# A change to a kernel

A Trainium2 kernel in raw Bass. Each change is traced through the code before it is run; then its result is given, and at the end why.

## The inputs

The reference program's inputs, by name, type and shape:

~~~text
L0_attn_x: float32 [2, 1024, 512]
L0_attn_w_qkv: float32 [512, 768]
L0_attn_w_o: float32 [512, 512]
L0_ffn_W_up: float32 [512, 512]
L0_ffn_gate_w: float32 [4, 512]
L0_ffn_expert_bias: float32 [4]
L0_ffn_lora_A: float32 [4, 8, 512]
L0_ffn_lora_B: float32 [4, 512, 8]
L1_attn_Wq: float32 [512, 512]
L1_attn_Wk: float32 [128, 512]
L1_attn_Wv: float32 [128, 512]
L1_attn_Wo: float32 [512, 512]
L1_ffn_gate_q: int32 [1792, 512]
L1_ffn_gate_absmax: float32 [14336]
L1_ffn_up_q: int32 [1792, 512]
L1_ffn_up_absmax: float32 [14336]
L1_ffn_down_q: int32 [512, 1792]
L1_ffn_down_absmax: float32 [14336]
~~~

## The kernel

This version passes the check below. Parts that the changes do not touch are left out, as marked.

~~~python
from contextlib import ExitStack
import concourse.bass as bass
from concourse import mybir
F32 = mybir.dt.float32
BF16 = mybir.dt.bfloat16
I32 = mybir.dt.int32
ALU = mybir.AluOpType
ACT = mybir.ActivationFunctionType
AX = mybir.AxisListType
P = 128
T = 2048
D = 512
KC = D // P
NT = T // P
SEQ = 1024
NB = SEQ // P
H, KV, HD = 32, 8, 16
HALF = HD // 2
QK = (H + KV) * HD
QKV = QK + KV * HD
RB = QK // P
NE, NR = 4, 8
M = 1792
# ... lines 24 to 26 left out
WAVES = 32
NEG = -1.0e30
TAKEN = -3.0e38
NTILE = 2 * NB
SCOL = [P * j * (j + 1) // 2 for j in range(NB + 1)]
# ... lines 32 to 34 left out
CREDIT = 64
# ... lines 36 to 49 left out
CHUNKS = max_chunks()
# ... lines 51 to 60 left out
GROUP_BUFFERS = 4
# ... lines 62 to 64 left out
FAR = 1000.0
def kernel_program(nc, poly, x, wqkv0, wo0, wup, gate_lora, expert_bias, lora_b, wqkv1, wo1,
                   gate_q, gate_am, up_q, up_am, down_q, down_am,
                   rope_cos, rope_sin, ident, causal, quantile, kappa, out):
    qkT = [nc.dram_tensor(f"qkT_{l}", [3, 2, QK, SEQ], BF16, kind="Internal").ap() for l in (0, 1)]
# ... lines 70 to 75 left out
    ctx = ExitStack()
    with ctx:
        sems = {}
        def sem(name):
            if name not in sems:
                sems[name] = ctx.enter_context(nc.semaphore(name))
            return sems[name]
        def sb(c, name, shape, dt=F32):
            return c.enter_context(nc.sbuf_tensor(name, shape, dt))
        resid = sb(ctx, "resid", [P, NT, D])
        identf = sb(ctx, "identf", [P, P])
# ... lines 87 to 92 stand in the diff
        def credit_dma(eng, *names):
            for n in names:
                eng.sem_inc(sem(n), ONE_DMA)
        def credit(eng, l, *names):
            for n in names:
                eng.sem_inc(sem(f"{n}_{l}"), CREDIT)
# ... lines 99 to 113 left out
        def project_buffers(c, l):
            b = {}
            for k in range(2):
# ... lines 117 to 123 left out
                b["rs", k] = sb(c, f"rs{l}{k}", [P, 1])
                b["r", k] = sb(c, f"r{l}{k}", [P, QK])
                b["parts", k] = sb(c, f"parts{l}{k}", [P, 3, RB, P], BF16)
                b["v", k] = sb(c, f"v{l}{k}", [P, KV * HD])
                b["zm", k] = sb(c, f"zm{l}{k}", [P, NE * NR])
                b["zT", k] = sb(c, f"zT{l}{k}", [NE * NR, P])
            for n in range(4):
                b["t", n] = sb(c, f"rope_t{l}{n}", [P, H + KV, HALF])
            b["d1"] = sb(c, f"d1{l}", [P, RB, P])
            b["wqkv"] = sb(c, f"wqkv{l}", [P, KC, QKV])
# ... lines 134 to 139 stand in the diff
                b["lb"] = sb(c, "lb", [NE * NR, D])
                b["bias"] = sb(c, "bias", [P, NE])
                b["rank"] = sb(c, "rank", [P, NE])
# ... lines 143 to 147 left out
        QKV_PS = banks[:, 0:2, :].rearrange("p a n -> p (a n)")
        UP_PS = banks[:, 2, :]
        TX_PS = banks[:, 3, :].rearrange("p (c n) -> p c n", c=KC)
# ... lines 151 to 156 stand in the diff
            return (i - k) * 8 * N_STORES[l]
        def project_sync(eng, l, b, wqkv):
            def s(n):
# ... lines 160 to 172 left out
            for dst, src in loads:
                eng.dma_start(dst, src).then_inc(s("weights_in"), 16)
            def body(i, pos, seq, k, last):
                eng.wait_ge(sem(f"parts_ready_{l}"), CREDIT + i + 1)
                stand_alone(eng)
                for part in range(3):
                    dst = qkT[l][part, seq].rearrange("(c p) t -> p c t", p=P)
                    eng.dma_start(dst[:, :, bass.ts(pos, P)], b["parts", k][:, part]).then_inc(s(f"stored{k}"), 16)
# ... lines 181 to 185 left out
                eng.dma_start(v_d[l][seq][bass.ts(pos, P), :], b["v", k][:, :]).then_inc(s(f"stored{k}"), 16)
                if l == 1:
                    eng.dma_start(xT_d[:, :, bass.ts(i, P)], b["xT", k][:, :, :]).then_inc(s(f"stored{k}"), 16)
                elif not (isinstance(i, int)):
                    eng.wait_ge(sem("x_used_0"), CREDIT + i + 1)
                    stand_alone(eng)
                    eng.dma_start(b["xin", k][:, :], x[bass.ts(i + 2, P), :]).then_inc(s(f"x_in{k}"), 16)
# ... lines 193 to 195 left out
        def project_tensor(pe, l, b):
            def transpose_x(i, k):
                pe.wait_ge(sem(f"xn_ready_{l}"), CREDIT + i + 1)
# ... lines 199 to 205 stand in the diff
                pe.wait_ge(sem(f"xT_ready_{l}"), CREDIT + i + 1)
                pe.wait_ge(sem(f"qkv_free_{l}"), CREDIT + i)
                for lo, hi in ((0, 512), (512, QKV)):
                    for c in range(KC):
                        mm = nc.tensor.matmul(QKV_PS[:, lo:hi], b["xT", k][:, c, :], b["wqkv"][:, c, lo:hi],
                                              start=(c == 0), stop=(c == KC - 1))
                mm.then_inc(sem(f"qkv_done_{l}"), 1)
                if l == 0:
# ... lines 214 to 217 left out
                    for c in range(KC):
                        mm = nc.tensor.matmul(GL_PS, b["xT", k][:, c, :], b["gl"][:, c, :],
                                              start=(c == 0), stop=(c == KC - 1))
                    mm.then_inc(sem("gl_done_0"), 1)
                if not last:
                    transpose_x(i + 1, 1 - k)
                pe.wait_ge(sem(f"r_ready_{l}"), CREDIT + i + 1)
                pe.wait_ge(sem(f"tr_free_{l}"), CREDIT + i)
# ... lines 226 to 231 stand in the diff
                    pe.wait_ge(sem("zT_ready_0"), CREDIT + i + 1)
                    nc.tensor.matmul(UP_PS, b["zT", k][:, :], b["lb"][:, :], start=False,
                                     stop=True).then_inc(sem("up_done_0"), 1)
            over_tiles(pe, body)
        def project_scalar(act, l, b):
            def head(i, k):
                act.wait_ge(sem(f"var_ready_{l}"), CREDIT + i + 1)
                nc.scalar.activation(b["sd", k][:, :], b["mv", k][:, 1:2], ACT.Sqrt,
                                     bias=b["eps"][:, :]).then_inc(sem(f"sd_ready_{l}"), 1)
# ... lines 241 to 247 stand in the diff
            def body(i, pos, seq, k, last):
                if not last:
                    head(i + 1, 1 - k)
                    act.wait_ge(sem(f"qkv_done_{l}" if l else "gl_done_0"), CREDIT + i)
                    if l:
                        act.wait_ge(sem(f"stored{1 - k}_1"), ONE_DMA + slot_stores(l, i + 1, 1 - k))
                    copy_x(i + 1, 1 - k)
# ... lines 255 to 260 stand in the diff
            over_tiles(act, body)
        def project_vector(v, l, b):
            dve = nc.vector
            credit(v, l, "var_ready", "xn_ready", "qkv_free", "r_ready", "zm_ready", "tr_free",
# ... lines 265 to 267 left out
                for e in range(NE):
                    dve.memset(b["rank"][:, e:e + 1], float(NE - e))
            v.drain().then_inc(sem(f"consts_ready_{l}"), 1)
# ... lines 271 to 276 stand in the diff
                    src = b["xin", k][:, :]
                    v.wait_ge(sem(f"x_in{k}_0"), (i - k) * 8 + 16)
                else:
# ... lines 280 to 285 left out
                dve.reciprocal(b["rs", k][:, :], b["sd", k][:, :])
                v.drain()
                v.wait_ge(sem(f"x_transposed_{l}"), CREDIT + i - 1)
                dve.tensor_scalar(b["xn", k][:, :], src, b["mv", k][:, 0:1], b["rs", k][:, :],
                                  ALU.subtract, ALU.mult).then_inc(sem(f"xn_ready_{l}"), 1)
            norm(0, 0)
            def body(i, pos, seq, k, last):
# ... lines 293 to 312 left out
                if l == 0:
# ... lines 314 to 327 left out
                    dve.tensor_tensor(b["zm", k][:, :].rearrange("p (e r) -> p e r", e=NE),
                                      GL_PS[:, NE:].rearrange("p (e r) -> p e r", e=NE),
                                      b["oh"][:, :].rearrange("p (e a) -> p e a", a=1).to_broadcast([P, NE, NR]),
                                      ALU.mult).then_inc(sem("zm_ready_0"), 1)
# ... lines 332 to 334 left out
                dve.tensor_copy(b["parts", k][:, 1], b["d1"][:, :, :])
                v.drain()
                dve.tensor_tensor(b["parts", k][:, 2], b["d1"][:, :, :], b["parts", k][:, 1], ALU.subtract)
# ... lines 338 to 370 left out
        def dequantise_gate_up(pool, b):
            nc.gpsimd.memset(b["token"][:, :], 0.0)
            pool.drain()
            def load(m, c, u):
                q_d, am_d = ((gate_q, gate_am), (up_q, up_am))[m]
                k, cols = u % 2, slice(u * DQ, (u + 1) * DQ)
                pool.dma_start(b["q", k][:, :], q_d[bass.ts(c, P), cols]).then_inc(sem(f"dq_moved{k}"), 16)
                for h in range(2):
                    pool.dma_start(b["am", k][64 * h:64 * h + 64, :],
                                   am_d[bass.ds(c * 2 + h, 1), cols].to_broadcast([64, DQ])).then_inc(sem(f"dq_moved{k}"), 16)
            def tile(m, c, u, following):
# ... lines 382 to 386 left out
                dequantise(pool, nc.gpsimd, b["q", k][:, :], b["am", k][:, :], b["res", k][:, :],
                           b["sign"][:, :], b["mag"][:, :], b["acc"][:, :])
                pool.dma_start(w_d[m][bass.ds(c, 1), :, cols].rearrange("a p n -> (a p) n"),
                               b["res", k][:, :]).then_inc(sem(f"dq_moved{k}"), 16)
            load(0, 0, 0)
            for m in range(2):
                with pool.Fori(0, KC - 1) as c:
                    for u in range(4):
                        tile(m, c, u, (m, c, u + 1) if u < 3 else (m, c + 1, 0))
                for u in range(4):
# ... lines 397 to 403 stand in the diff
        SIGNS = 3 * NTEST + NB - 1
        OPENING = 2 * NTILE
        TILES = NTEST + NTILE
        WINDOW_AT = [4 + 9 * q // NTEST for q in range(NTEST)]
        STORES_AT = {NSTEP - 3: range(0, 4), NSTEP - 2: range(4, 10), NSTEP - 1: range(10, NTILE)}
# ... lines 409 to 412 left out
        def pair_buffers(c):
# ... lines 414 to 418 left out
            for k in range(2):
                b["V", k] = sb(c, f"V{k}", [P, NB, 32])
                b["NM", k] = sb(c, f"NM{k}", [P, 2, SEQ], BF16)
                b["O", k] = sb(c, f"O{k}", [P, NB, 2 * HD])
                b["OT", k] = sb(c, f"OT{k}", [P, P])
                b["rs", k] = sb(c, f"rs{k}", [P, 2, 2])
                b["parts", k] = sb(c, f"mparts{k}", [P, 4, 2, 3], BF16)
                b["rest", k] = sb(c, f"rest{k}", [P, 2, 4])
                b["turned", k] = sb(c, f"turned{k}", [6, 4 * P], BF16)
                b["S", k] = sb(c, f"S{k}", [P, 2, SCOL[NB]])
                for n in STATE:
                    b[n, k] = sb(c, f"{n}{k}", [P, 2, NB])
# ... lines 431 to 444 stand in the diff
            b["Y"] = sb(c, "Y", [P, SEQ])
            b["ones"] = sb(c, "ones", [P, P], BF16)
            b["far_below"] = sb(c, "far_below", [P, P], BF16)
# ... lines 448 to 450 left out
            b["after"] = sb(c, "after", [P, 2, NB, 8])
            b["settled"] = sb(c, "settled", [P, 2, NB])
            b["open"] = sb(c, "open", [P, 32])
            b["openT"] = sb(c, "openT", [P, 32])
            b["row"] = sb(c, "row", [P, 1])
# ... lines 456 to 461 stand in the diff
        def score_ps(x):
            return banks[:, 2 * (x % 2):2 * (x % 2) + 2, :].rearrange("p a n -> p (a n)")
        def score_T(s):
            return banks[:, 4 + s % 2, :].rearrange("p (h q) -> p h q", h=2)
        def window_tile(w, last):
            return OPENING + w * TILES - (NTILE if last else 0)
        def store_tile(w):
            return OPENING + w * TILES + NTEST
# ... lines 470 to 478 left out
        def pair_sync(eng, b):
            def load(w):
# ... lines 481 to 483 left out
                for part in range(3):
# ... lines 485 to 487 left out
                    for rep in range(3 if part < 2 else 2):
                        at = (3 * part + rep) * HD
                        eng.dma_start(b["Q", k][at:at + HD, :, :], qr).then_inc(sem(f"qk_in{k}_1"), 16)
                        at = (part + 3 * rep) * HD
                        eng.dma_start(b["K", k][at:at + HD, :], kr).then_inc(sem(f"qk_in{k}_1"), 16)
            def load_v(w):
# ... lines 494 to 497 left out
                eng.dma_start(b["V", k][:, :, 0:HD], vr[:, :, g * HD:(g + 1) * HD]).then_inc(sem(f"v_in{k}_1"), 16)
# ... lines 499 to 509 left out
            eng.dma_start(b["quant"][:, :], quantile).then_inc(sem("tables_in"), 16)
            eng.dma_start(b["kappa"][:, :], kappa).then_inc(sem("tables_in"), 16)
# ... lines 512 to 526 left out
            for k in range(2):
                eng.wait_ge(sem(f"o_out{k}_1"), ONE_DMA + 16 * WAVES // 2)
        def pair_tensor(pe, b):
            def products(x, r, j, k, lacking):
                ps = score_ps(x)
                for lo in range(0, width(j), 512):
                    hi = min(lo + 512, width(j))
                    diagonal = hi == width(j)
                    mm = nc.tensor.matmul(ps[:, lo:hi], b["Q", k][:, r, j * P:(j + 1) * P], b["K", k][:, lo:hi],
                                          start=True, stop=not (diagonal or lacking is not None))
                    if diagonal:
                        mm = nc.tensor.matmul(ps[:, j * P:(j + 1) * P], identb[:, :], causalb[:, :],
                                              start=False, stop=lacking is None)
                    if lacking is not None:
                        mm = nc.tensor.matmul(ps[:, lo:hi], b["far_below"][:, :], lacking[:, lo:hi], start=False, stop=True)
                return mm
            def stored_scores(n, w, k, first):
# ... lines 544 to 546 left out
                pe.wait_ge(sem("s_used_1"), CREDIT + first + (n - 1))
                products(n, r, j, k, None).then_inc(sem("s_done_1"), 1)
            def below(q, w, k, first):
                r, j = TESTED[q]
                pe.wait_ge(sem("s_used_1"), CREDIT + first + (q - 1))
                pe.wait_ge(sem("y_ready_1"), CREDIT + w * NTEST + (q + 1))
                products(q, r, j, k, b["y", q % 3]).then_inc(sem("s_done_1"), 1)
            def turn_max(half, w, outs):
# ... lines 555 to 557 left out
                for j in range(4):
                    mm = nc.tensor.matmul(banks[0:6, 7, j * P:(j + 1) * P], b["parts", half][:, j, :, :].rearrange("p r a -> p (r a)"),
                                          identb[:, :], start=True, stop=True)
                mm.then_inc(sem("max_in_psum_1"), 1)
            def scores(s, w, k):
                p, c = STEPS[s]
                q0, wide = columns(s)
                if c == 0:
                    pe.wait_ge(sem("mask_ready_1"), CREDIT + w * NTILE + 4 * (p + 1))
# ... lines 567 to 570 left out
                nc.tensor.matmul(out[:, :, 0:wide], b["ones"][0:3, :], b["NM", k % 2][0:3, :, q0:q0 + wide], start=True, stop=False)
                nc.tensor.matmul(out[:, :, 0:wide], b["K", k][:, c * P:(c + 1) * P], b["Q", k][:, :, q0:q0 + wide],
                                 start=False, stop=False)
                for r in range(2):
                    for j in range(q0 // P, 2 * p + 2):
                        at = j * P - q0
                        x = SCOL[j] + c * P
                        mm = nc.tensor.matmul(out[:, r, at:at + P], b["M"][:, r, x:x + P], identb[:, :],
                                              start=False, stop=(r == 1 and j == 2 * p + 1))
                mm.then_inc(sem("st_done_1"), 1)
            def values(s, w, k):
# ... lines 582 to 588 left out
                for j in range(q0 // P, 2 * p + 2):
                    for r in range(2):
                        g, at = 2 * (j - 2 * p) + r, j * P - q0
                        mm = nc.tensor.matmul(PAIR_OT[32 * g:32 * g + 32, :], b["V", k % 2][:, c, :],
                                              b["PT", slot(s)][:, r, at:at + P], start=(c == 0), stop=(c == j))
                mm.then_inc(sem("av_done_1"), 1)
            def rows(p, w, turned):
# ... lines 596 to 598 left out
                nc.tensor.transpose(PAIR_TURN, b["OT", p % 2][:, :], identf[:, :]).then_inc(sem("rows_done_1"), 1)
            def turn(w, k, before, here, following, ahead):
                b4 = (k - 1) % PAIR_BUFFERS
                for i in range(NSTEP):
# ... lines 603 to 617 left out
                    if ahead and i in STORES_AT:
                        for n in STORES_AT[i]:
                            stored_scores(n, w + 2, (k + 2) % PAIR_BUFFERS, store_tile(w))
                if before:
# ... lines 622 to 642 stand in the diff
                    else:
                        act.wait_ge(sem("t4_ready_1"), CREDIT + w * 2 + 1)
                act.wait_ge(sem("signed_1"), CREDIT + w * SIGNS + (m - 1))
                x = SCOL[j]
                nc.scalar.activation(b["junk", (m + k) % 2][:, 0:width(j)], b["S", k % 2][:, r, x:x + width(j)], ACT.Sign,
                                     bias=b["probe", k % 2][:, r, 0, j:j + 1], scale=-1.0,
                                     accum_out=b["cnt", k % 2][:, r, j:j + 1]).then_inc(sem("signed_1"), 1)
# ... lines 650 to 655 left out
            def copy_max(half, w, k):
# ... lines 657 to 659 left out
                nc.scalar.activation(b["turned", half][:, :], banks[0:6, 7, :], ACT.Copy).then_inc(sem("max_turned_1"), 1)
            def copy_out(p, w):
                act.wait_ge(sem("av_done_1"), CREDIT + w * NSTEP + LAST_STEP[p] + 1)
                act.wait_ge(sem("rows_done_1"), CREDIT + w * 4 + (p - 1))
                nc.scalar.activation(b["OT", p % 2][:, :], PAIR_OT, ACT.Copy).then_inc(sem("ot_copied_1"), 1)
            def turn(w, k, before, here, following, ahead):
                nxt = (k + 1) % PAIR_BUFFERS
                for s in range(NSTEP + 1):
                    if s < NSTEP:
                        if before:
                            exp(s, w - 1)
                            if s - 1 in LAST_STEP:
                                copy_out(LAST_STEP.index(s - 1), w - 1)
                        if here and s - 3 in TURN_AT:
# ... lines 674 to 696 stand in the diff
            probe, ends = b["probe", k][:, rs, :, 1:NB], b["ends", k][:, rs, :, :, 1:NB]
            flag, move, gap = b[f"{tmp}flag"][:, rs, :, 1:NB], b[f"{tmp}move"][:, rs, :, :, 1:NB], b[f"{tmp}gap"][:, rs, :, 1:NB]
            heads = rs.stop - rs.start
            value = probe[:, :, 1, :]
            ts(flag[:, :, 0, :], value, -FROZEN, None, ALU.is_gt)
            ts(flag[:, :, 1, :], value, FROZEN, None, ALU.is_lt)
            for end in range(2):
                tt(move[:, :, end], probe, ends[:, :, end], ALU.subtract)
# ... lines 705 to 725 left out
        def load_down(pool, b, c, k):
            cols = slice(k * D // 2, (k + 1) * D // 2)
            pool.dma_start(b["q"][:, :], down_q[bass.ts(c, P), cols]).then_inc(sem("dw_moved"), 16)
# ... lines 729 to 732 left out
        def dequantise_down(pool, b, c, k, part):
            e = nc.gpsimd
            q, am, res, sign, mag, acc = (b[n][:, :] for n in ("q", "am", "res", "sign", "mag", "acc"))
            if part == 0:
                pool.wait_ge(sem("dw_moved"), (c * 2 + k) * 64 + 48)
                e.tensor_tensor(b["token"][:, :], b["token"][:, :], b["token"][:, :], ALU.mult)
                centre(pool, e, q, sign, mag)
# ... lines 740 to 743 left out
            else:
                rescale(pool, e, am, res, sign, acc)
                pool.dma_start(wd_d[bass.ds(c, 1), :, k * D // 2:(k + 1) * D // 2].rearrange("a p n -> (a p) n"),
                               res).then_inc(sem("dw_moved"), 16)
# ... lines 748 to 754 stand in the diff
            pool.drain()
# ... lines 756 to 780 stand in the diff
                        pool.wait_ge(sem("signed_1"), CREDIT + w * SIGNS + rnd * NTEST + (r + 1) * (NB - 1))
                        stand_alone(pool)
                        g.tensor_tensor(b["probe", k][:, r, 1, 1:NB], b["excess"][:, r, 1:NB], b["cnt", k][:, r, 1:NB],
                                        ALU.subtract)
                        pool.drain()
                        bracket(pool, g, b, "p", k, slice(r, r + 1))
                        if rnd < 2:
# ... lines 788 to 801 left out
        def pair_vector(v, b):
            dve = nc.vector
            def store_scores(n, w, k, first):
                j, r = divmod(n, 2)
                x = SCOL[j]
                v.wait_ge(sem("s_done_1"), CREDIT + first + (n + 1))
                dve.tensor_scalar(b["S", k % 2][:, r, x:x + width(j)], score_ps(n)[:, 0:width(j)], 1.0, None, ALU.mult,
                                  ALU.max, accum_out=b["max", k % 2][:, r, j:j + 1]).then_inc(sem("s_used_1"), 1)
# ... lines 810 to 823 left out
            def normalise(p, w, k):
# ... lines 825 to 830 left out
                dve.tensor_tensor(b["O", k % 2][:, 2 * p:2 * p + 2, :].rearrange("p j (r d) -> p j r d", r=2), turned[:, :, :, 0:HD],
                                  b["rs", p % 2][:, :, :].rearrange("p j (r o) -> p j r o", o=1).to_broadcast([P, 2, 2, HD]),
                                  ALU.mult).then_inc(sem("o_normal_1"), 1)
            def window(w, k, first, between):
                for n in range(NTEST + 2):
# ... lines 836 to 838 left out
                    if n < NTEST:
                        r, j = TESTED[n]
                        dve.tensor_scalar(b["y", n % 3][:, 0:width(j)], b["S", k % 2][:, r, SCOL[j]:SCOL[j] + width(j)],
                                          b["probe", k % 2][:, r, 0, j:j + 1], None, ALU.is_ge, ALU.add,
                                          accum_out=b["cnt", k % 2][:, r, j:j + 1]).then_inc(sem("y_ready_1"), 1)
                    if n >= 2:
                        q = n - 2
                        r, j = TESTED[q]
                        v.wait_ge(sem("s_done_1"), CREDIT + first + (q + 1))
                        v.sem_inc(sem("below_seen"), 1)
                        dve.max(b["top8"][:, r, j, :], score_ps(q)[:, 0:width(j)]).then_inc(sem("s_used_1"), 1)
                v.drain()
            def choose(k):
                cnt, t = b["cnt", k][:, :, 1:NB], b["probe", k][:, :, 0, 1:NB]
                u1, u2, u3, u4 = (b[f"v{n}"][:, :, 1:NB] for n in range(1, 5))
# ... lines 854 to 872 left out
                    dve.tensor_reduce(b["theta"][:, r, 1:NB], pick[:, r, 1:NB, :], AX.X, ALU.add)
                v.drain()
                dve.tensor_tensor(b["theta"][:, :, 1:NB], b["theta"][:, :, 1:NB], u2, ALU.add)
                v.drain()
                for r in range(2):
                    dve.tensor_tensor(after[:, r, 1:NB, :], top[:, r, 1:NB, :], each(b["theta"][:, r, 1:NB]), ALU.is_ge)
                v.drain()
                for r in range(2):
                    dve.tensor_reduce(b["v4"][:, r, 1:NB], after[:, r, 1:NB, :], AX.X, ALU.add)
# ... lines 882 to 920 left out
            def count4(w, k):
                v.wait_ge(sem("t4_ready_1"), CREDIT + w * 2 + 2)
                for j in range(1, NB):
                    if j % 3 == 1 and j > 1:
                        v.drain()
                    dve.tensor_scalar(b["y", j % 3][:, 0:width(j)], b["S", k][:, 1, SCOL[j]:SCOL[j] + width(j)],
                                      b["probe", k][:, 1, 0, j:j + 1], None, ALU.is_ge, ALU.add,
                                      accum_out=b["cnt", k][:, 1, j:j + 1])
                v.drain()
                v.wait_ge(sem("signed_1"), CREDIT + (w + 1) * SIGNS)
                dve.tensor_tensor(b["probe", k][:, 0, 1, 1:NB], b["excess"][:, 0, 1:NB], b["cnt", k][:, 0, 1:NB], ALU.subtract)
                dve.tensor_scalar(b["probe", k][:, 1, 1, 1:NB], b["cnt", k][:, 1, 1:NB], 2.0, -2.0 * TARGET, ALU.mult, ALU.add)
                v.drain()
                bracket(v, dve, b, "v", k, slice(0, 2))
            def mask(n, w, k):
# ... lines 936 to 939 left out
                dve.tensor_scalar(b["M"][:, r, x:x + width(j)], b["S", k][:, r, x:x + width(j)], b["theta"][:, r, j:j + 1], NEG,
                                  ALU.is_lt, ALU.mult).then_inc(sem("mask_ready_1"), 1)
            def turn(w, k, before, here, following, ahead):
# ... lines 943 to 951 left out
                if here:
# ... lines 953 to 955 left out
                    for n in range(NTILE):
# ... lines 957 to 959 left out
                        if ahead and n > 0:
                            v.wait_ge(sem("mask_ready_1"), CREDIT + w * NTILE + n)
                            store_scores(n - 1, w + 2, two, store_tile(w))
                    if ahead:
                        v.wait_ge(sem("mask_ready_1"), CREDIT + w * NTILE + NTILE)
# ... lines 965 to 969 left out
            credit(v, "h", "parts_ready")
            for e in range(8):
                dve.memset(b["iota8"][:, e:e + 1], float(e))
            dve.memset(b["theta"][:, :, :], NEG / 10)
            dve.memset(b["open"][:, :], 0.0)
            dve.memset(b["ones"][:, :], 1.0)
            dve.tensor_scalar(b["far_below"][:, :], identf[:, :], NEG, None, ALU.mult)
            for k in range(2):
                dve.memset(b["V", k][:, :, HD:32], 0.0)
# ... lines 979 to 985 stand in the diff
            v.drain()
            over_turns(v, turn)
# ... lines 988 to 1003 left out
                b["rs", k] = sb(c, f"grs{k}", [P, 2, 4])
                b["parts", k] = sb(c, f"gparts{k}", [P, 4, 4, 3], BF16)
# ... lines 1006 to 1011 left out
            b["ones"] = sb(c, "gones", [P, P], BF16)
            return b
        OT_BANK = banks[:, 6, 0:2 * P]
        TURN_BANK = banks[:, 7, 0:2 * P]
# ... lines 1016 to 1022 left out
        def group_sync(eng, b):
            def load(u):
                k, seq, g = u % GROUP_BUFFERS, u // KV, u % KV
# ... lines 1026 to 1028 left out
                for part in range(3):
# ... lines 1030 to 1032 left out
                    for rep in range(3 if part < 2 else 2):
                        at = (3 * part + rep) * HD
                        eng.dma_start(b["Q", k][at:at + HD, :, :], qr).then_inc(sem(f"qk_in{k}_0"), 16)
                        at = (part + 3 * rep) * HD
                        eng.dma_start(b["K", k][at:at + HD, :], kr).then_inc(sem(f"qk_in{k}_0"), 16)
            def load_v(u):
                k, seq, g = u % 2, u // KV, u % KV
# ... lines 1040 to 1042 left out
                eng.dma_start(b["V", k][:, :, 0:HD], vr[:, :, g * HD:(g + 1) * HD]).then_inc(sem(f"v_in{k}_0"), 16)
# ... lines 1044 to 1074 left out
        def group_tensor(pe, b):
            def chunk(n, k, u):
                j, lo, wide, heads = (CHUNKS[0] + CHUNKS[1])[n]
# ... lines 1078 to 1081 left out
                for i, h in enumerate(heads):
                    at = i * wide
                    mm = nc.tensor.matmul(max_bank(n)[:, at:at + wide], b["Q", k][:, h, j * P:(j + 1) * P],
                                          b["K", k][:, lo:lo + wide], start=True, stop=not diagonal)
                    if diagonal:
                        mm = nc.tensor.matmul(max_bank(n)[:, at + wide - P:at + wide], identb[:, :], causalb[:, :],
                                              start=False, stop=True)
                mm.then_inc(sem("s_done_0"), 1)
            def turn_max(half, u, outs):
# ... lines 1091 to 1093 left out
                for j in range(4):
                    mm = nc.tensor.matmul(banks[0:12, 7, j * P:(j + 1) * P], b["parts", half][:, j, :, :].rearrange("p h a -> p (h a)"),
                                          identb[:, :], start=True, stop=True)
                mm.then_inc(sem("max_in_psum_0"), 1)
            def scores(s, k, u):
# ... lines 1099 to 1108 left out
                    nc.tensor.matmul(out[a], b["ones"][32 * a:32 * a + 3, :], b["NM", k % 2][32 * a:32 * a + 3, :, q0:q0 + wide],
                                     start=True, stop=False)
                for a in range(2):
                    mm = nc.tensor.matmul(out[a], b["K", k][:, c * P:(c + 1) * P], b["Q", k][:, 2 * a:2 * a + 2, q0:q0 + wide],
                                          start=False, stop=(c < 2 * p))
                if c >= 2 * p:
                    for a in range(2):
                        mm = nc.tensor.matmul(out[a][:, :, 0:P], causalb[:, :],
                                              identb[:, :].rearrange("p (o q) -> p o q", o=1).to_broadcast([P, 2, P]),
                                              start=False, stop=True)
                mm.then_inc(sem("st_done_0"), 1)
            def values(s, k, u):
# ... lines 1121 to 1127 left out
                for h in range(4):
                    mm = nc.tensor.matmul(OT_BANK[32 * h:32 * h + 32, 2 * P - wide:2 * P], b["V", k % 2][:, c, :],
                                          b["PT", slot(s)][:, h, 0:wide], start=(c == 0), stop=(c == 2 * p + 1))
                mm.then_inc(sem("av_done_0"), 1)
            def rows(p, u, turned):
# ... lines 1133 to 1135 left out
                for a in range(2):
                    mm = nc.tensor.transpose(TURN_BANK[:, a * P:(a + 1) * P], b["OT", p % 2][:, a * P:(a + 1) * P], identf[:, :])
                mm.then_inc(sem("rows_done_0"), 1)
# ... lines 1139 to 1176 left out
        def group_scalar(act, b):
# ... lines 1178 to 1184 left out
            def copy_max(half, k, u):
                act.wait_ge(sem("max_in_psum_0"), CREDIT + 2 * u + half + 1)
                act.wait_ge(sem(f"nm_in{half}{1 - k % 2}_0"), (u + k % 2) * 32)
                nc.scalar.activation(b["turned", half][:, :], banks[0:12, 7, :], ACT.Copy).then_inc(sem("max_turned_0"), 1)
            def copy_out(p, u):
                act.wait_ge(sem("av_done_0"), CREDIT + u * NSTEP + LAST_STEP[p] + 1)
                act.wait_ge(sem("rows_done_0"), CREDIT + u * 4 + (p - 1))
                nc.scalar.activation(b["OT", p % 2][:, :], OT_BANK, ACT.Copy).then_inc(sem("ot_copied_0"), 1)
# ... lines 1193 to 1204 left out
            for half in range(2):
                act.wait_ge(sem("max_in_psum_0"), CREDIT + half + 1)
                nc.scalar.activation(b["turned", half][:, :], banks[0:12, 7, :], ACT.Copy).then_inc(sem("max_turned_0"), 1)
            exp(0, 0, 0)
            over_units(act, unit)
        def group_vector(v, b):
            dve = nc.vector
            def largest(n, u):
                j, lo, wide, heads = (CHUNKS[0] + CHUNKS[1])[n]
                v.wait_ge(sem("s_done_0"), CREDIT + u * NCHUNK + (n + 1))
                first, last = heads[0], heads[-1] + 1
                dst = b["more"][:, first:last, j - 4:j - 3] if lo else b["max"][:, first:last, j:j + 1]
                src = max_bank(n)[:, 0:wide * len(heads)].rearrange("p (h n) -> p h n", n=wide)
                dve.tensor_reduce(dst, src, AX.X, ALU.max).then_inc(sem("max_done_0"), 1)
# ... lines 1219 to 1235 left out
            def normalise(p, k, u):
# ... lines 1237 to 1242 left out
                dve.tensor_tensor(b["O", k % 2][:, 2 * p:2 * p + 2, :].rearrange("p j (h d) -> p j h d", h=4), turned[:, :, :, 0:HD],
                                  b["rs", p % 2][:, :, :].rearrange("p j (h o) -> p j h o", o=1).to_broadcast([P, 2, 4, HD]),
                                  ALU.mult).then_inc(sem("o_normal_0"), 1)
# ... lines 1246 to 1280 left out
        def output_sync(eng, l, b, wo):
# ... lines 1282 to 1289 left out
            def store(i, k):
                if l == 1:
                    eng.wait_ge(sem("y_added_1"), CREDIT + i + 1)
                    stand_alone(eng)
                    eng.dma_start(out[bass.ts(i, P), :], b["res", k][:, :]).then_inc(sem(f"out{k}"), 16)
# ... lines 1295 to 1313 left out
        def output_tensor(pe, l, b):
            def turn(i, k):
                pe.wait_ge(sem(f"o_in{k}_{l}"), (i - k) * 8 + 16)
                pe.wait_ge(sem(f"oT_ready_{l}"), CREDIT + i - 1)
                for c in range(KC):
                    mm = nc.tensor.transpose(ot_bank(k)[:, c, :], b["o", k][:, c * P:(c + 1) * P], identf[:, :])
                mm.then_inc(sem(f"o_turned_{l}"), 1)
# ... lines 1321 to 1323 left out
            def body(i, pos, seq, k, last):
# ... lines 1325 to 1328 left out
                for c in range(KC):
                    mm = nc.tensor.matmul(banks[:, 2 + k, :], b["oT", k][:, c, :], b["wo"][:, c, :],
                                          start=(c == 0), stop=(c == KC - 1))
                mm.then_inc(sem(f"y_done_{l}"), 1)
            over_tiles(pe, body)
        def output_scalar(act, l, b):
            credit(act, l, "oT_ready")
            def body(i, pos, seq, k, last):
                act.wait_ge(sem(f"o_turned_{l}"), CREDIT + i + 1)
                act.wait_ge(sem(f"y_done_{l}"), CREDIT + i - 1)
                nc.scalar.activation(b["oT", k][:, :, :], ot_bank(k), ACT.Copy).then_inc(sem(f"oT_ready_{l}"), 1)
            over_tiles(act, body)
        def output_vector(v, l, b):
            credit(v, l, "y_added")
            def body(i, pos, seq, k, last):
# ... lines 1344 to 1346 left out
                dst = b["res", k][:, :] if l else token_tile(i)
# ... lines 1348 to 1374 left out
        def ffn_tensor(pe, b):
            credit(pe, "f", "gu_done", "down_done")
            with pe.Fori(0, TB // 2) as t:
                for k in range(2):
                    tb = t * 2 + k
                    pe.wait_ge(sem(f"ffx_in{k}"), t * 16 + 16)
                    for m in range(MC):
                        pe.wait_ge(sem(f"w_in{m // 2}"), 16 * 2)
                        pe.wait_ge(sem("h_ready_f"), CREDIT + tb * MC + (m - 1))
                        for u in range(2):
                            for c in range(KC):
                                mm = nc.tensor.matmul(banks[:, 2 * u + m % 2, :], b["w"][:, u, c, m * P:(m + 1) * P],
                                                      b["x", k][:, c, :], start=(c == 0), stop=(c == KC - 1))
                        mm.then_inc(sem("gu_done_f"), 1)
                    pe.wait_ge(sem("wd_in"), 16)
                    pe.wait_ge(sem("h_ready_f"), CREDIT + (tb + 1) * MC)
                    for a in range(TW // P):
                        pe.wait_ge(sem("down_added_f"), CREDIT + tb * (TW // P) + (a - 3))
                        for m in range(MC):
                            mm = nc.tensor.matmul(banks[:, 4 + a, :], b["h"][:, m, a * P:(a + 1) * P], b["wd"][:, m, :],
                                                  start=(m == 0), stop=(m == MC - 1))
                        mm.then_inc(sem("down_done_f"), 1)
        def ffn_scalar(act, b):
            credit(act, "f", "sil_ready")
            with act.Fori(0, TB) as tb:
                for m in range(MC):
                    act.wait_ge(sem("gu_done_f"), CREDIT + tb * MC + (m + 1))
                    act.wait_ge(sem("h_ready_f"), CREDIT + tb * MC + (m - 1))
                    nc.scalar.activation(b["sil", m % 2][:, :], banks[:, m % 2, :], ACT.Silu).then_inc(sem("sil_ready_f"), 1)
# ... lines 1404 to 1519 left out
def shape_constants():
# ... lines 1521 to 1534 left out
    quantile, kappa = np.zeros((P, NB), np.float32), np.zeros((P, NB), np.float32)
# ... lines 1536 to 1579 left out
~~~

## The check

Each version is built for the chip and then run in the instruction-level simulator with its race detector on. The run must end, and the outputs must be finite and agree with the reference within bounds. A version can fail by a data race, a semaphore race, a deadlock, NaN or inf, wrong values, a read of memory that it has not written, or a refusal by the build. The simulator fills memory that was never written with NaN and refuses most reads of bytes that still belong to an earlier tile. The race detector takes semaphore waits and drains, with what follows from them, as order. Queue order serves between TensorE's matmuls and transposes, except in the row-tile case below; on another engine it does not order a compute instruction's write after an earlier compute instruction's read, whatever the distance. It also counts as data races, when nothing orders them, two engines on one PSUM bank and 32-partition quadrant, reads included; two matmuls from different row tiles of one tiling mode into one bank and quadrant; and two Pool instructions in which different Q7 cores both read or both write the same 16 partitions, the cores being counted from each operand's start partition. A wait on an engine's compute instruction covers its earlier compute instructions. Most reads of SBUF or PSUM bytes last written under another tensor's name are refused, padding included.

## Change 1, to the kernel above

~~~diff
--- before.py
+++ after.py
@@ -87,6 +87,10 @@
         identb = sb(ctx, "identb", [P, P], BF16)
         causalf = sb(ctx, "causalf", [P, P])
         causalb = sb(ctx, "causalb", [P, P], BF16)
+        norms = sb(ctx, "norms", [P, 2, H, NB])
+        key_norms = sb(ctx, "key_norms", [P, 2, NB])
+        by_head_f = sb(ctx, "by_head_f", [P, P // HD])
+        by_head = sb(ctx, "by_head", [P, P // HD], BF16)
         banks = ctx.enter_context(nc.psum_tensor("banks", [P, 8, 512], F32))
         def stand_alone(eng):
             eng.wait_ge(sem("started"), 1)
@@ -134,6 +138,9 @@
             b["cos"] = sb(c, f"cos{l}", [P, NB, HALF])
             b["sin"] = sb(c, f"sin{l}", [P, NB, HALF])
             b["eps"] = sb(c, f"eps{l}", [P, 1])
+            if l == 1:
+                for k in range(2):
+                    b["sq", k] = sb(c, f"sq{k}", [P, RB, P], BF16)
             if l == 0:
                 b["wup"] = sb(c, "wup", [P, KC, D])
                 b["gl"] = sb(c, "gl", [P, KC, NE + NE * NR])
@@ -151,6 +158,7 @@
         TR_PS = banks[:, 4:6, :].rearrange("p a n -> p (a n)")[:, 0:QK].rearrange("p (c n) -> p c n", c=RB)
         GL_PS = banks[:, 6, 0:NE + NE * NR]
         ZT_PS = banks[0:NE * NR, 7, 0:P]
+        NORM_PS = banks[:, 6, 0:H]
         N_WEIGHTS = [9, 3]
         N_STORES = [4, 5]
         def slot_stores(l, i, k):
@@ -199,7 +207,7 @@
                 for c in range(KC):
                     mm = nc.tensor.transpose(TX_PS[:, c, :], b["xn", k][:, c * P:(c + 1) * P], identf[:, :])
                 mm.then_inc(sem(f"x_transposed_{l}"), 1)
-            credit(pe, l, "x_transposed", "qkv_done", "gl_done", "r_transposed", "z_transposed", "up_done")
+            credit(pe, l, "x_transposed", "qkv_done", "gl_done", "r_transposed", "z_transposed", "up_done", "norms_done")
             pe.wait_ge(sem(f"weights_in_{l}"), 16 * N_WEIGHTS[l])
             transpose_x(0, 0)
             def body(i, pos, seq, k, last):
@@ -226,6 +234,12 @@
                 for c in range(RB):
                     mm = nc.tensor.transpose(TR_PS[:, c, :], b["r", k][:, c * P:(c + 1) * P], identf[:, :])
                 mm.then_inc(sem(f"r_transposed_{l}"), 1)
+                if l == 1:
+                    pe.wait_ge(sem("squared_1"), CREDIT + i + 1)
+                    pe.wait_ge(sem("norms_kept_1"), CREDIT + i)
+                    for c in range(RB - 1):
+                        mm = nc.tensor.matmul(NORM_PS[:, c * 8:c * 8 + 8], b["sq", k][:, c, :], by_head[:, :], start=True, stop=True)
+                    mm.then_inc(sem("norms_done_1"), 1)
                 if l == 0:
                     pe.wait_ge(sem("zm_ready_0"), CREDIT + i + 1)
                     nc.tensor.transpose(ZT_PS, b["zm", k][:, :], identf[:, :]).then_inc(sem("z_transposed_0"), 1)
@@ -241,7 +255,7 @@
             def copy_x(i, k):
                 act.wait_ge(sem(f"x_transposed_{l}"), CREDIT + i + 1)
                 nc.scalar.activation(b["xT", k][:, :, :], TX_PS, ACT.Copy).then_inc(sem(f"xT_ready_{l}"), 1)
-            credit(act, l, "sd_ready", "xT_ready", "part1_ready", "zT_ready")
+            credit(act, l, "sd_ready", "xT_ready", "part1_ready", "zT_ready", "squared", "norms_kept")
             act.wait_ge(sem(f"consts_ready_{l}"), 1)
             head(0, 0)
             copy_x(0, 0)
@@ -255,6 +269,15 @@
                 act.wait_ge(sem(f"r_transposed_{l}"), CREDIT + i + 1)
                 act.wait_ge(sem(f"stored{k}_{l}"), ONE_DMA + slot_stores(l, i, k))
                 nc.scalar.activation(b["parts", k][:, 0], TR_PS, ACT.Copy).then_inc(sem(f"part1_ready_{l}"), 1)
+                if l == 1:
+                    act.wait_ge(sem("part1_ready_1"), CREDIT + i + 1)
+                    act.wait_ge(sem("norms_done_1"), CREDIT + i - 1)
+                    nc.scalar.activation(b["sq", k][:, 0:RB - 1], b["parts", k][:, 0, 0:RB - 1], ACT.Square)
+                    nc.scalar.activation(b["sq", k][:, RB - 1], b["parts", k][:, 0, RB - 1], ACT.Square,
+                                         accum_out=key_norms[:, seq, bass.ds(pos, 1)]).then_inc(sem("squared_1"), 1)
+                    act.wait_ge(sem("norms_done_1"), CREDIT + i + 1)
+                    nc.scalar.activation(norms[:, seq, :, bass.ds(pos, 1)].rearrange("p h a -> p (h a)"), NORM_PS,
+                                         ACT.Copy).then_inc(sem("norms_kept_1"), 1)
                 if l == 0:
                     act.wait_ge(sem("z_transposed_0"), CREDIT + i + 1)
                     nc.scalar.activation(b["zT", k][:, :], ZT_PS, ACT.Copy).then_inc(sem("zT_ready_0"), 1)
@@ -271,6 +294,9 @@
             v.wait_ge(sem(f"weights_in_{l}"), 16 * N_WEIGHTS[l])
             if l == 0:
                 dve.tensor_copy(identb[:, :], identf[:, :])
+                dve.tensor_reduce(by_head_f[:, :], identf[:, :].rearrange("p (h d) -> p h d", d=HD), AX.X, ALU.add)
+                v.drain()
+                dve.tensor_copy(by_head[:, :], by_head_f[:, :])
                 dve.tensor_copy(causalb[:, :], causalf[:, :])
             def norm(i, k):
                 if l == 0:
@@ -397,7 +423,7 @@
                     tile(m, KC - 1, u, (m, KC - 1, u + 1) if u < 3 else (1, 0, 0) if m == 0 else None)
             for k in range(2):
                 pool.wait_ge(sem(f"dq_moved{k}"), 64 * 4 * KC)
-        STATE = ("max", "ssq", "cnt")
+        STATE = ("max", "cnt")
         PAIR_BUFFERS = 4
         TESTED = [(r, j) for r in range(2) for j in range(1, NB)]
         NTEST = len(TESTED)
@@ -431,14 +457,13 @@
                 b["probe", k] = sb(c, f"probe{k}", [P, 2, 2, NB])
                 b["ends", k] = sb(c, f"ends{k}", [P, 2, 2, 2, NB])
                 b["junk", k] = sb(c, f"junk{k}", [P, SEQ], BF16)
-                b["squares", k] = sb(c, f"squares{k}", [P, SEQ], BF16)
             for n in range(RING):
                 b["PT", n] = sb(c, f"PT{n}", [P, 2, 2 * P])
             for e in "pv":
                 b[f"{e}flag"] = sb(c, f"{e}flag", [P, 2, 2, NB])
                 b[f"{e}move"] = sb(c, f"{e}move", [P, 2, 2, 2, NB])
                 b[f"{e}gap"] = sb(c, f"{e}gap", [P, 2, 2, NB])
-            for n in ["v1", "v2", "v3", "v4", "theta", "half", "minus", "excess"]:
+            for n in ["v1", "v2", "v3", "v4", "theta", "minus", "excess"]:
                 b[n] = sb(c, n, [P, 2, NB])
             for k in range(3):
                 b["y", k] = sb(c, f"y{k}", [P, SEQ], BF16)
@@ -456,6 +481,11 @@
             b["any"] = sb(c, "any", [1, 1], I32)
             b["quant"] = sb(c, "quant", [P, NB])
             b["kappa"] = sb(c, "kappa", [P, NB])
+            for n in range(3):
+                b["guess", n] = sb(c, f"guess{n}", [P, WAVES, 2, NB])
+                b["table", n] = sb(c, f"table{n}", [P, NB])
+            b["by_tile"] = sb(c, "by_tile", [P, KV, 2, NB], BF16)
+            b["so_far"] = sb(c, "so_far", [P, KV, 2, NB])
             return b
         PAIR_OT = banks[:, 6, 0:P]
         PAIR_TURN = banks[:, 7, 0:P]
@@ -622,21 +652,17 @@
                     rows(3, w - 1, 2 * w + (2 if here else 0))
             credit(pe, 1, "s_done", "st_done", "av_done", "rows_done", "max_in_psum")
             pe.wait_ge(sem("att_consts_1"), 1)
+            nc.tensor.matmul(PAIR_OT, b["ones"][:, :], b["by_tile"][:, :, :, :].rearrange("p g s j -> p (g s j)"),
+                             start=True, stop=True).then_inc(sem("key_sums_1"), 1)
             for w in range(2):
                 for n in range(NTILE):
                     stored_scores(n, w, w, w * NTILE)
             over_turns(pe, turn)
         def pair_scalar(act, b):
-            def square(n, w, k, first):
-                j, r = divmod(n, 2)
-                m = n - 2
-                act.wait_ge(sem("s_used_1"), CREDIT + first + (n + 1))
-                act.wait_ge(sem("squared_1"), CREDIT + w * NTEST + (m - 1))
-                x = SCOL[j]
-                nc.scalar.activation(b["squares", m % 2][:, 0:j * P], b["S", k % 2][:, r, x:x + j * P], ACT.Square,
-                                     accum_out=b["ssq", k % 2][:, r, j:j + 1]).then_inc(sem("squared_1"), 1)
-            def sign(m, w, k):
+            def sign(m, w, k, first):
                 rnd, (r, j) = m // NTEST, TESTED[m % NTEST]
+                if rnd == 0:
+                    act.wait_ge(sem("s_used_1"), CREDIT + first + 2 * j + r + 1)
                 if j == 1:
                     if rnd < 3:
                         act.wait_ge(sem("t_ready_1"), CREDIT + w * 6 + rnd * 2 + (r + 1))
@@ -674,23 +700,18 @@
                             copy_max(TURN_AT.index(s - 3), w, k)
                     if following:
                         for m in range(2 * s, 2 * s + 2):
-                            sign(m, w + 1, nxt)
+                            sign(m, w + 1, nxt, NTILE if isinstance(w, int) and w == 0 else store_tile(w - 1))
                 for j in range(1, NB):
-                    if ahead:
-                        for r in range(2):
-                            square(2 * j + r, w + 2, k, store_tile(w))
                     if following:
-                        sign(3 * NTEST + j - 1, w + 1, nxt)
+                        sign(3 * NTEST + j - 1, w + 1, nxt, None)
                 if before:
                     copy_out(3, w - 1)
-            credit(act, 1, "p_ready", "max_turned", "ot_copied", "signed", "squared")
+            credit(act, 1, "p_ready", "max_turned", "ot_copied", "signed")
             act.wait_ge(sem("att_consts_1"), 1)
-            for n in range(2, NTILE):
-                square(n, 0, 0, 0)
+            act.wait_ge(sem("sums_ready_1"), 1)
+            nc.scalar.activation(norms[:, :, :, :], norms[:, :, :, :], ACT.Sqrt, scale=1.0 / HD).then_inc(sem("roots_ready_1"), 1)
             for m in range(SIGNS):
-                sign(m, 0, 0)
-            for n in range(2, NTILE):
-                square(n, 1, 1, NTILE)
+                sign(m, 0, 0, 0)
             over_turns(act, turn)
         def bracket(eng, e, b, tmp, k, rs):
             ts, tt = e.tensor_scalar, e.tensor_tensor
@@ -748,7 +769,6 @@
         def pair_gpsimd(pool, b, dw):
             g = nc.gpsimd
             credit(pool, 1, "t_ready", "t4_ready")
-            g.memset(b["half"][:, :, :], 0.5)
             g.memset(b["minus"][:, :, :], -1.0)
             for j in range(1, NB):
                 g.memset(b["excess"][:, :, j:j + 1], float(width(j) - 2 * TARGET))
@@ -756,25 +776,28 @@
             pool.wait_ge(sem("att_consts_1"), 1)
             pool.wait_ge(sem("tables_in"), 32)
             g.tensor_scalar(b["kappa"][:, :], b["kappa"][:, :], FAR, 1.0, ALU.mult, ALU.mult)
+            g.tensor_scalar(b["table", 0][:, :], b["quant"][:, :], 1.0, 1.0, ALU.mult, ALU.mult)
+            pool.drain()
+            for n, op in ((1, ALU.subtract), (2, ALU.add)):
+                g.tensor_tensor(b["table", n][:, :], b["quant"][:, :], b["kappa"][:, :], op)
+            pool.drain()
+            pool.wait_ge(sem("roots_ready_1"), 1)
+            for n in range(3):
+                g.tensor_tensor(b["guess", n][:, :, :, :].rearrange("p w r j -> p (w r) j"), norms[:, :, :, :].rearrange("p s h j -> p (s h) j"),
+                                b["table", n][:, :].rearrange("p (a j) -> p a j", a=1).to_broadcast([P, 2 * WAVES, NB]), ALU.mult)
             pool.drain()
             def wave(w, k, c):
+                pool.wait_ge(sem("mask_ready_1"), CREDIT + (w - 2) * NTILE + 1)
+                stand_alone(pool)
+                probe, ends = b["probe", k], b["ends", k]
+                def guess(n):
+                    return b["guess", n][:, bass.ds(w, 1), :, :].rearrange("p a r j -> p (a r) j")
+                g.tensor_copy(probe[:, :, 0, :], guess(0))
+                for end in range(2):
+                    g.tensor_copy(ends[:, :, end, 0, :], guess(1 + end))
+                    g.memset(ends[:, :, end, 1, :], (2 - 4 * end) * FAR)
+                pool.drain()
                 for r in range(2):
-                    rs = slice(r, r + 1)
-                    pool.wait_ge(sem("squared_1"), CREDIT + w * NTEST + (NTEST - 1 + r))
-                    stand_alone(pool)
-                    u1 = b["pmove"][:, rs, 0, 0, 1:NB]
-                    far = b["pmove"][:, rs, 0, 1, 1:NB]
-                    probe, ends = b["probe", k][:, rs, :, 1:NB], b["ends", k][:, rs, :, :, 1:NB]
-                    g.tensor_tensor(u1, b["ssq", k][:, rs, 1:NB], b["half"][:, rs, 1:NB], ALU.pow)
-                    for end in range(2):
-                        g.memset(ends[:, :, end, 1, :], (2 - 4 * end) * FAR)
-                    pool.drain()
-                    for dst, tab in ((probe[:, :, 0, :], "quant"), (far, "kappa")):
-                        g.tensor_tensor(dst, u1, b[tab][:, 1:NB].rearrange("p (a n) -> p a n", a=1), ALU.mult)
-                    pool.drain()
-                    for end, op in enumerate((ALU.subtract, ALU.add)):
-                        g.tensor_tensor(ends[:, :, end, 0, :], probe[:, :, 0, :], far, op)
-                    pool.drain()
                     pool.sem_inc(sem("t_ready_1"), 1)
                 for rnd in range(3):
                     for r in range(2):
@@ -979,7 +1002,22 @@
             v.drain()
             for k in range(2):
                 dve.memset(b["V", k][:, :, HD:HD + 1], 1.0)
+            dve.tensor_tensor(b["by_tile"][:, :, :, :].rearrange("p g s j -> p g (s j)"),
+                              by_head[:, :].rearrange("p (g a) -> p g a", a=1).to_broadcast([P, KV, 2 * NB]),
+                              key_norms[:, :, :].rearrange("p (a s) j -> p a (s j)", a=1).to_broadcast([P, KV, 2 * NB]), ALU.mult)
             v.drain().then_inc(sem("att_consts_1"), 1)
+            so_far, tiles = b["so_far"], PAIR_OT.rearrange("p (g s j) -> p g s j", g=KV, s=2)
+            dve.memset(so_far[:, :, :, 0:1], 0.0)
+            v.wait_ge(sem("key_sums_1"), 1)
+            for j in range(1, NB):
+                v.drain()
+                dve.tensor_tensor(so_far[:, :, :, j], so_far[:, :, :, j - 1], tiles[:, :, :, j - 1], ALU.add)
+            v.drain()
+            for s in range(2):
+                heads = norms[:, s].rearrange("p (g h) j -> p g h j", g=KV)
+                dve.tensor_tensor(heads, heads, so_far[:, :, s, :].rearrange("p g (a j) -> p g a j", a=1).to_broadcast([P, KV, H // KV, NB]),
+                                  ALU.mult)
+            v.drain().then_inc(sem("sums_ready_1"), 1)
             for w in range(2):
                 for n in range(NTILE):
                     store_scores(n, w, w, w * NTILE)
~~~

### Trace

1. Hunks in order.
 (a) Kernel-wide SBUF: `norms` [P,2,32,8], `key_norms` [P,2,8], `by_head_f`, `by_head`.
 (b) Layer-1 projection: `sq` 0/1, [P,5,128] BF16.
 (c) `NORM_PS`: bank 6, columns 0:32.
 (d) TensorE: credit for `norms_done`; four matmuls per tile in layer 1.
 (e) ScalarE: credits for `squared` and `norms_kept`; two Squares and a copy per tile.
 (f) VectorE: builds `by_head` in layer 0.
 (g) Pair buffers: `ssq`, `squares`, `half` go; `guess`, `table`, `by_tile`, `so_far` come.
 (h) Pair TensorE: one matmul into `PAIR_OT`, semaphore `key_sums_1`.
 (i) Pair ScalarE: `square` goes; `sign` takes `first`; one Sqrt, `roots_ready_1`.
 (j) Pair Pool: `half` memset goes; tables and guesses up front; new head of `wave`, waiting on `mask_ready_1`.
 (k) Pair VectorE: `by_tile`, prefix sums, `sums_ready_1`.

2. `by_head`. The reduce views `identf` as [P,8,16] and sums over 16, so `by_head_f[p,h]` is 1 where p//16 = h. The reduce output is fp32, a drain follows, and the BF16 copy is exact. The VectorE wait on `weights_in` stands before the block. The tensor lives in `ctx`, so later phases see the same name. No hole here.

3. Layer-1 shapes. RB = 640/128 = 5. Blocks c = 0..3 hold the 32 query heads and block 4 the keys. `matmul(NORM_PS[:, c*8:c*8+8], sq[:, c, :], by_head)` contracts 128 rows and yields [128 tokens, 8 heads]; four fill 32 columns. Can the repeated `start=True` in one bank damage earlier columns? The Trainium skill's PSUM page says only bits are cleared over the zero region, never data, and nothing accumulates afterwards. The columns survive.

4. `sq` producer and reader. Tile 0: ScalarE copies `parts[0][:,0]`, waits `part1_ready_1` ≥ 65 (its own copy landed), then `norms_done_1` ≥ 63, met by the credit of 64. Two Squares run and the second raises `squared_1` to 65. TensorE waits `squared_1` ≥ 65 and `norms_kept_1` ≥ 64, multiplies, and raises `norms_done_1` to 65. ScalarE waits for 65 and copies, giving `norms_kept_1` = 65. Tile 2 reuses `sq` 0: the wait is `norms_done_1` ≥ 65, which is tile 0's read. Tile 15 waits `norms_kept_1` ≥ 79, after tile 14. The counts agree.

5. Does ScalarE overwrite `parts[k][:,0]` at tile i+2 while its own Square of tile i may still read it? Between them stands `act.wait_ge(sem("norms_done_1"), CREDIT + i + 1)`, which follows TensorE's wait on `squared_1`, raised by the second Square and covering the first. Ordered.

6. Deadlock in the projection? Within TensorE tile i the order is qkv, `transpose_x(i+1)`, r transposes, norms. ScalarE tile i does `head(i+1)` and `copy_x(i+1)` first, then the r copy, the squares, and the wait on `norms_done`. TensorE's `transpose_x(i+1)` needs `head(i+1)`, issued before any new wait of that tile. The norms wait needs only Squares that follow the r transposes. No cycle is closed.

7. Bank 6 in layer 1: `GL_PS` is touched only for l = 0, and the other layer-1 areas are banks 0-1, 3 and 4-5. TensorE write and ScalarE read alternate through `norms_done` and `norms_kept`, so there is no bank collision.

8. Coverage. `norms[:, seq, :, bass.ds(pos, 1)]` takes 32 values with step 8; over 2 sequences and 8 positions all 512 are written. `key_norms` gets 16 columns by `accum_out`, fp32. `seq` is an integer. Is a register-addressed output directly behind a register-valued wait a trouble on ScalarE? The deciding builder rule is not printed; the operand is an ordinary strided SBUF output.

9. Key sums. `by_tile` is [P,8,16] = `by_head` times `key_norms`, written before the drain that raises `att_consts_1`; `ones` is set earlier. TensorE waits on that. The output is 8·2·8 = 128 columns, equal to `PAIR_OT`, and every row holds the head's sum for each tile. VectorE waits `key_sums_1` ≥ 1, then adds j = 1..7 with a drain before each, taking one PSUM input per instruction. Can a later TensorE write to bank 6 meet these reads? `values` follows exponentials that ScalarE issues only after `sums_ready_1`. The opening scores use banks 0-3. Ordered. How `key_norms` from the projection is ordered to this phase lies in left-out phase code; the buffers per phase need that boundary in any case.

10. Sqrt. `norms` is multiplied in place with a [P,8,4,8] pattern, three free dims as in `normalise`. Column j = 0 becomes 0, and the root of 0 is 0. ScalarE waits `sums_ready_1` and Pool waits `roots_ready_1`. Chain: TensorE after `att_consts_1`, VectorE, ScalarE, Pool, then `t_ready_1` back to ScalarE. Nothing on it waits for a later link.

11. Pool set-up. `kappa` is scaled, drained, and `table` 1 and 2 read it afterwards; another drain precedes `guess`. `norms` as [P,64,8] matches `(w r)` = 32·2. All operands are SBUF and start at partition 0, so the Q7 split is the same. Legal.

12. `wave`. `probe`, `ends` and `cnt` of parity k were last read for wave w-2 by `window`, `choose` and `bracket`. The wait `CREDIT + (w - 2) * NTILE + 1` is the first mask of w-2, issued on VectorE after `choose`. For w = 0 it asks 33 and for w = 1 it asks 49, both under the credit that the other `mask_ready_1` waits presuppose; the crediting line is left out. For w = 2 it asks 65, raised in turn 0, while wave 2 belongs to turn 1. No deadlock. One drain precedes both `t_ready_1` increments, and six per wave remain: 2 + 2·2.

13. `sign` lost the indirect wait on stored scores. Round 0 now waits `s_used_1` ≥ CREDIT + first + 2j + r + 1, and tile n = 2j + r is exactly the (n+1)th store. Wave 0: first = 0. Wave 1, signed in turn 0: 16. Wave 2, in turn 1: `store_tile(0)` = 32 + 14 = 46, where turn 0 stores it. Middle waves: `store_tile(w - 1)`, the turn that stores w+1. Calls with `None` have m ≥ 42, so rnd = 3, and the value is unused. Does a loop call reach m ≥ 42? Twenty-one passes of two end at 41. It closes.

14. Removed blocks. The printed waits on the old pair-phase `squared_1` sat in `square` and the old `wave`, both gone; `ssq`, `half` and `squares` have no printed reader left. Overwriting S for w+2 still follows `signed_1` ≥ (w+1)·SIGNS in `count4`.

15. Values. The old guess was the root of the sum of squared scores over earlier keys times `quant`; the new one is the root of |q|²·Σ|k|²/16, with the same units and same key range. It only seeds the bracketing, which counts real scores. Whether rows left open are repaired is in left-out lines (`open`, `any`). The drift is modest.

16. Space: the pair phase grows by roughly 5 KiB and others by about 2 to 5 KiB; the total cannot be formed.

17. Weighing. No certain fault appears. The riskiest new access is Pool's rewrite of `probe` and `ends` without the old per-head wait, closed by `pool.wait_ge(sem("mask_ready_1"), CREDIT + (w - 2) * NTILE + 1)`. Remaining doubts are SBUF room and the coarser starting guess. The forecast is a pass.

Verdict before the run: it passes the check (chance of passing: 77 in 100).

### Result

The version passed the check.

## Why change 1 passed

A near version failed with a data race:

~~~text
PsumBankConflict: PSUM bank conflict (core 0): DVE READ(banks) and the earlier Activation READ(banks) both use PSUM bank 4, partitions 0-31, and nothing orders them: the earlier instruction is Activation instruction #502 and engine DVE is only synchronized with Activation instructions through #501.
Prior Instruction I-12108 : ACT Activation wait:S[norms_done_1]>=R[Activation_tmp_12105] out=[dt.bfloat16@sq0_set:[[640, 128], [1, 512]]] in=[dt.float32@banks_set+2048:[[4096, 128], [1, 512]], 0, 1, 0] func=ActivationFunctionType.Square 
[cut]
~~~

From that version to this one:

~~~diff
--- before.py
+++ after.py
@@ -232,6 +232,4 @@
                 pe.wait_ge(sem(f"r_ready_{l}"), CREDIT + i + 1)
                 pe.wait_ge(sem(f"tr_free_{l}"), CREDIT + i)
-                if l == 1:
-                    pe.wait_ge(sem("squared_1"), CREDIT + i)
                 for c in range(RB):
                     mm = nc.tensor.transpose(TR_PS[:, c, :], b["r", k][:, c * P:(c + 1) * P], identf[:, :])
@@ -273,7 +271,8 @@
                 nc.scalar.activation(b["parts", k][:, 0], TR_PS, ACT.Copy).then_inc(sem(f"part1_ready_{l}"), 1)
                 if l == 1:
+                    act.wait_ge(sem("part1_ready_1"), CREDIT + i + 1)
                     act.wait_ge(sem("norms_done_1"), CREDIT + i - 1)
-                    nc.scalar.activation(b["sq", k][:, 0:RB - 1], TR_PS[:, 0:RB - 1], ACT.Square)
-                    nc.scalar.activation(b["sq", k][:, RB - 1], TR_PS[:, RB - 1], ACT.Square,
+                    nc.scalar.activation(b["sq", k][:, 0:RB - 1], b["parts", k][:, 0, 0:RB - 1], ACT.Square)
+                    nc.scalar.activation(b["sq", k][:, RB - 1], b["parts", k][:, 0, RB - 1], ACT.Square,
                                          accum_out=key_norms[:, seq, bass.ds(pos, 1)]).then_inc(sem("squared_1"), 1)
                     act.wait_ge(sem("norms_done_1"), CREDIT + i + 1)
~~~

The near version broke on bank 4, not on bank 6. `TR_PS` covers 640 columns, banks 4 and 5. VectorE is likely let in once ScalarE's copy of `TR_PS` raises `part1_ready_1`, so any ScalarE read of `TR_PS` after that copy can meet VectorE's read. In this version the Squares take `b["parts", k][:, 0, 0:RB - 1]`, which is SBUF, and the wait `act.wait_ge(sem("part1_ready_1"), CREDIT + i + 1)` puts them after the copy has landed. The copy is then ScalarE's last access to banks 4 and 5 for the tile.

The near version squared `TR_PS[:, 0:RB - 1]`. The message names that instruction: I-12108, func Square, input `banks_set+2048`, and 4 x 512 = 2048 is the start of bank 4. VectorE was synchronized only through Activation #501, likely the copy, while the Square was #502. VectorE's wait and read are left out; likely they form `d1`.

The near version's TensorE wait on `squared_1` ordered only the next transposes, not VectorE. With the Squares off PSUM that order is no longer needed.

The deciding rule, from the check, the message and the Trainium skill's PSUM page alike: two engines may not touch one bank and quadrant unordered, reads included.

On a chip. No chip run of this version is shown, and a pass in the simulator leaves that open.

The trace in hindsight. The forecast was right. Steps 4 and 5 carried most of it: they follow the Squares reading `parts` after `part1_ready_1` and close the reuse of `sq` and `parts`. The gap is in step 7, which tests bank 6 only; banks 4 and 5 are listed but the order of ScalarE and VectorE on `TR_PS` is never asked. Step 17 therefore names Pool's `probe` rewrite as the riskiest access, while the near version broke on the Squares' source. Steps 8, 9, 12, 15 and 16 lean on left-out lines or a guess; the pass settles, for the check, the phase boundary for `key_norms`, the credit on `mask_ready_1`, the coarser guess and the SBUF room.

To carry over. When a change adds a second reader of a PSUM region on one engine, check whether another engine is released by a semaphore raised before that read. Reading the SBUF copy, after a wait on that copy's own semaphore, keeps the added reads off the bank.
